# A change to a kernel

A Trainium2 kernel in raw Bass. Each change is traced through the code before it is run; then its result is given, and at the end why.

## The inputs

From the reference program:

~~~python
kernel_name = 'mk_adj_ffn_d1_adj_r2_9f2adb'
~~~

The reference program's inputs, by name, type and shape:

~~~text
x: float32 [2048, 512]
adj: float32 [2048, 2048]
L0_gnn_W_seq: float32 [512, 512]
L0_gnn_a1: float32 [32]
L0_gnn_a2: float32 [32]
L0_gnn_W_out: float32 [512, 512]
L0_gnn_b_out: float32 [512]
L0_ffn_proj: float32 [512, 16]
L0_ffn_C1: float32 [16, 256]
L0_ffn_Win1: float32 [513, 256]
L0_ffn_Wout1: float32 [2048, 256]
L0_ffn_C2: float32 [16, 256]
L0_ffn_Win2: float32 [2049, 256]
L0_ffn_Wout2: float32 [512, 256]
~~~

## The kernel

This version passes the check below. Parts that the changes do not touch are left out, as marked.

~~~python
from contextlib import ExitStack
import concourse.bass as bass
from concourse import mybir
F32 = mybir.dt.float32
F32R = mybir.dt.float32r
BF16 = mybir.dt.bfloat16
F8 = mybir.dt.float8e4
I8 = mybir.dt.int8
I32 = mybir.dt.int32
ALU = mybir.AluOpType
ACT = mybir.ActivationFunctionType
AX = mybir.AxisListType
P = 128
def gat_ffn(nc, x, adj_t, w_seq, a1, a2, w_out, b_out, proj, c1, win1, wout1_t, c2, win2, wout2_t, out):
    N, D = x.shape
    DH = a1.shape[0]
    H = D // DH
    T = N // P
    KD = D // P
    E, R = c1.shape
    KR = R // P
    O = win2.shape[0] - 1
    KO = O // P
    C = 4
    CT = N // C
    EPS = 1e-5
    EDGE = 8.0
    DV = DH + 1
# ... lines 29 to 34 left out
    BANKS = 8
# ... lines 36 to 45 left out
    with ExitStack() as ctx:
        def sem(name):
            return ctx.enter_context(nc.semaphore(name))
        psum = [ctx.enter_context(nc.psum_tensor(f"bank{b}", [P, 512], F32)) for b in range(BANKS)]
# ... lines 50 to 52 left out
        def place(name, shape, dt=F32, over=None):
            size = size_of[dt]
            for n in shape[1:]:
                size *= n
            size = -(-size // 32) * 32
            offset = at[0] if over is None else over
            if over is None:
                at[0] += size
            assert offset + size <= SBUF_END, (name, offset + size - SBUF_END)
            return nc.alloc_sbuf_tensor_at(name, shape, dt, offset=offset)
        ident = place("ident", [P, P])
        ROWS_AT = at[0]
        rows = place("rows", [P, T, D])
        x_rows = rows
        hidden = rows
# ... lines 68 to 83 left out
        sums = place("sums", [P, T, 2, DV])
        scaled = place("scaled", [P, T, 2, DH])
# ... lines 86 to 88 left out
        scale_n = place("scale_n", [P, T, 2])
        at[0] = SETUP_AT
        w_seq_sb = place("w_seq_sb", [P, KD, D])
        a12 = place("a12", [P, 2, DH])
        wa = place("wa", [P, KD, 2 * H])
        wa_prod = place("wa_prod", [P, 2, KD, D])
        adj_stage = place("adj_stage", [P, 2, N])
        xn = [place(f"xn{i}", [P, D]) for i in range(2)]
        xn_t = [place(f"xn_t{i}", [P, KD, P]) for i in range(2)]
        s1_t = place("s1_t", [H, N])
        stats = place("stats", [P, T, 6])
        mean_var = place("mean_var", [P, T, 2])
        std = place("std", [P, T])
        rstd = place("rstd", [P, T])
# ... lines 103 to 119 stand in the diff
        stage = [place(f"stage{i}", [P, PIECE]) for i in range(2)]
        W_OUT_AT = at[0]
        w_out_hi = place("w_out_hi", [P, KD, D], F32R)
        w_out_lo = place("w_out_lo", [P, KD, D], F32R)
        b_hi = place("b_hi", [1, D], F32R)
        b_lo = place("b_lo", [1, D], F32R)
        ones = place("ones", [1, P], F32R)
# ... lines 127 to 136 stand in the diff
        x2 = place("x2", [P, T, D])
        win1_hi = place("win1_hi", [P, KD, R], F32R)
        win1_lo = place("win1_lo", [P, KD, R], F32R)
        wout1_hi = place("wout1_hi", [P, KR, O], F32R)
        wout1_lo = place("wout1_lo", [P, KR, O], F32R)
        win2_hi = place("win2_hi", [P, KO, R], F32R)
        win2_lo = place("win2_lo", [P, KO, R], F32R)
        a_all = place("a_all", [P, T, 3 * E], F32R)
        u_sb = place("u_sb", [P, T, E])
        c_hl = place("c_hl", [3 * E, 2, R], F32R)
# ... lines 147 to 153 stand in the diff
        rstd2 = place("rstd2", [P, T])
        WORK_AT = at[0]
        hq = [place(f"hq{i}", [P, D]) for i in range(2)]
        h_hi = [place(f"h_hi{i}", [P, KD, P], F32R) for i in range(2)]
        h_lo = [place(f"h_lo{i}", [P, KD, P], F32R) for i in range(2)]
        y_exp = place("y_exp", [P, 2, D])
# ... lines 160 to 165 stand in the diff
        out_rows = place("out_rows", [P, 2, D], F32, STAGE_AT + 4 * KR * CT)
        at[0] = WORK_AT
        z_tmp = place("z_tmp", [P, KR, CT])
        z2_hi = place("z2_hi", [P, KR, CT], F32R)
        z2_lo = place("z2_lo", [P, KR, CT], F32R)
        h_full = [place(f"h_full{i}", [P, CT]) for i in range(2)]
        hr_hi = [place(f"hr_hi{i}", [P, CT], F32R) for i in range(HR)]
        hr_lo = [place(f"hr_lo{i}", [P, CT], F32R) for i in range(HR)]
        a_t = place("a_t", [3 * E, CT], F32R, W_OUT_AT + 8 * KD * D)
# ... lines 175 to 196 left out
        def stage_of(n):
            hi = pieces[n][1]
# ... lines 199 to 233 left out
        scale_ready = sem("scale_ready")
        scaled_ready = sem("scaled_ready")
        head_done = sem("head_done")
# ... lines 237 to 240 left out
        small_ready = sem("small_ready")
        hq_in = [sem(f"hq_in{i}") for i in range(2)]
        h_turned = sem("h_turned")
# ... lines 244 to 255 left out
        xn2_ready = sem("xn2_ready")
        xn2_turned = sem("xn2_turned")
        xn2_hi_ready = sem("xn2_hi_ready")
        xn2_lo_ready = sem("xn2_lo_ready")
        u_done = sem("u_done")
        u_ready = sem("u_ready")
        z1_pre_done = sem("z1_pre_done")
# ... lines 263 to 277 left out
        z1_hi_ready = sem("z1_hi_ready")
        z1_ready = sem("z1_ready")
# ... lines 280 to 295 left out
        def _(sp):
            for i in range(2):
                sp.sem_inc(out_saved[i], 16)
# ... lines 299 to 305 left out
            with sp.Fori(1, T // 2) as tp:
                for i in range(2):
                    sp.wait_ge(edges_ready, 2 * tp + i - 1)
                    sp.sem_inc(sp_passed_waits)
# ... lines 310 to 321 left out
            with sp.Fori(1, H // 2) as hp:
                for i in range(2):
                    sp.wait_ge(neg_cut, SIGNS + T * (2 * hp + i - 1))
                    sp.sem_inc(sp_passed_waits)
# ... lines 326 to 333 left out
            sp.wait_ge(vals_ready, H)
            for n in range(W_OUT_PIECES):
                load_piece(n)
            sp.dma_start(proj_sb[:], proj.rearrange("(k p) n -> p k n", p=P)).then_inc(small_in, 16)
# ... lines 338 to 340 left out
            sp.wait_ge(neg_cut, SIGNS + T * H)
            sp.wait_ge(pos_dve, N_PDVE * H)
            sp.wait_ge(pos_pool, N_POOL * H)
            for q in range(2):
                sp.dma_start(x2[:, q * TQ:(q + 1) * TQ, :], x_view[:, q * TQ:(q + 1) * TQ, :]).then_inc(x2_in[q], 16)
            sp.wait_ge(head_done, ONE + H)
            def load_hidden(tp):
                for i in range(2):
                    if tp > 0:
                        sp.wait_ge(h_turned, 2 * tp + i - 1)
                    sp.dma_start(hq[i][:], hidden[:, 2 * tp + i, :]).then_inc(hq_in[i], 16)
            load_hidden(0)
            for s in range(3):
                sp.dma_start(c_raw[s * E:(s + 1) * E, 0, :], c1).then_inc(small_in, 16)
                sp.dma_start(c_raw[s * E:(s + 1) * E, 1, :], c2).then_inc(small_in, 16)
            load_piece(W_OUT_PIECES)
            for tp in range(1, T // 2):
                load_hidden(tp)
                load_piece(W_OUT_PIECES + tp)
                if tp in (1, 2):
                    q = 1 + tp
                    sp.dma_start(x2[:, q * TQ:(q + 1) * TQ, :], x_view[:, q * TQ:(q + 1) * TQ, :]).then_inc(x2_in[q], 16)
            for n in range(W_OUT_PIECES + T // 2, len(pieces)):
                load_piece(n)
            with sp.Fori(0, T // 2) as tp:
                for i in range(2):
                    sp.wait_ge(o_ready, ONE + 2 * tp + i + 1)
                    sp.sem_inc(sp_passed_waits)
# ... lines 369 to 372 left out
        TPC = T // C
# ... lines 374 to 380 left out
        def _(pool):
            pool.sem_inc(head_done, ONE)
            nc.gpsimd.memset(ident[:], 1.0).then_inc(ident_ready, 1)
# ... lines 384 to 387 left out
            nc.gpsimd.partition_all_reduce(guard[:], smax[:], P, bass.bass_isa.ReduceOp.max).then_inc(guard_ready, 1)
            def cut_pos(h, j):
# ... lines 390 to 395 left out
                nc.gpsimd.tensor_tensor(m[:, 1, :].bitcast(I32), edges[:, j, :].bitcast(I32), m[:, 0, :].bitcast(I32),
                                        ALU.subtract).then_inc(pos_pool, 1)
            def combine(h):
                pool.wait_ge(scale_ready, h + 1)
                nc.gpsimd.tensor_tensor(scaled[:], sums[:, :, :, 0:DH], scale_n[:].unsqueeze(3).to_broadcast([P, T, 2, DH]),
                                        ALU.mult).then_inc(scaled_ready, 1)
                pool.wait_ge(scaled_ready, h + 1)
                nc.gpsimd.tensor_tensor(hidden[:, :, bass.ds(DH * h, DH)], scaled[:, :, 0, :], scaled[:, :, 1, :],
                                        ALU.add).then_inc(head_done, 1)
            def lo_piece(n):
                pool.wait_ge(w_hi_ready, n + 1)
                nc.gpsimd.tensor_tensor(pieces[n][2], stage_of(n), pieces[n][1].bitcast(F32), ALU.subtract)\
                    .then_inc(w_lo_ready, 1)
            def head(h, is_last):
                for j in range(GROUP, T):
                    cut_pos(h, j)
# ... lines 412 to 421 stand in the diff
            with pool.Fori(0, H - 1) as h:
                head(h, False)
            head(H - 1, True)
            nc.gpsimd.iota(k_int[:], pattern=[[1, E]], base=1, channel_multiplier=0).then_inc(k_ready, 1)
            for n in range(W_OUT_PIECES, len(pieces)):
                lo_piece(n)
            for c in range(C):
                pool.wait_ge(a_ready, (c * TPC) // TH + 1)
                if c > 0:
                    pool.wait_ge(a_turned, c)
                nc.gpsimd.tensor_copy(a_col[:], a_all[:, c * TPC:(c + 1) * TPC, :].bitcast(F32)).then_inc(a_col_ready, 1)
        @block.scalar
        def _(act):
            act.sem_inc(seq_ready, ONE)
            act.sem_inc(gate2_ready, ONE)
            act.sem_inc(h_full_ready, ONE)
            act.wait_ge(dve_step, T + 1 + T)
            nc.scalar.activation(std[:], mean_var[:, :, 1], ACT.Sqrt).then_inc(std_ready, 1)
            def copy_xn_t(t, i):
                act.wait_ge(xn_turned, t + 1)
                act.wait_ge(proj_done, t + 1)
                nc.scalar.activation(xn_t[i][:].rearrange("p k n -> p (k n)"), psum[i][:, :], ACT.Copy).then_inc(xn_t_ready, 1)
            def adj_tile(tp, i):
                act.wait_ge(adj_in[i], 16 * tp + 16)
                nc.scalar.activation(edges[:, bass.ds(2 * tp + i, 1), :].rearrange("p a n -> p (a n)"), adj_stage[:, i, :],
                                     ACT.Copy, scale=EDGE).then_inc(edges_ready, 1)
# ... lines 448 to 467 left out
            def sign(h, i, j):
# ... lines 469 to 471 left out
                nc.scalar.activation(signs[:, j % SIGNS, :], s1_bc[i][:], ACT.Sign,
                                     bias=s12[:, j, bass.ds(H + h, 1)]).then_inc(signs_act, 1)
# ... lines 474 to 488 left out
            wait_s1(H // 2 - 1, 1)
            def hi_piece(n):
                act.wait_ge(piece_in[n % 2], 16 * (n // 2 + 1))
                nc.scalar.activation(pieces[n][1], stage_of(n), ACT.Copy).then_inc(w_hi_ready, 1)
            for j in range(T):
                sign(H - 1, 1, j)
                if j >= T - W_OUT_PIECES:
                    hi_piece(j - (T - W_OUT_PIECES))
            def copy_h_hi(t, i):
                act.wait_ge(h_turned, t + 1)
                act.wait_ge(y_done, t + 1)
                nc.scalar.activation(flat_kn(h_hi[i][:]), psum[i][:, :], ACT.Copy).then_inc(h_hi_ready, 1)
            def exp_y(t, i):
                act.wait_ge(y_done, 2 + t + 1)
                act.wait_ge(x2_ready, t + 1)
# ... lines 504 to 531 stand in the diff
                    act.wait_ge(z1_pre_done, KR * q + k + 1)
                    nc.scalar.activation(z1_pre[:, q, k, :], psum[6][:, :], ACT.Copy).then_inc(z1_pre_ready, 1)
            def ent_root(half, which):
                if which == 0:
                    act.wait_ge(var_ready, half + 1)
                    nc.scalar.activation(col["std"][:], col["var"][:], ACT.Sqrt).then_inc(var_std_ready, 1)
                else:
                    act.wait_ge(delta_ready, half + 1)
                    nc.scalar.activation(ent["root"][:], ent["msq"][:], ACT.Sqrt).then_inc(root_ready, 1)
            act.sem_inc(y_low_ready, 2)
# ... lines 542 to 557 stand in the diff
                n += 1
            def copy_a_t(c):
                act.wait_ge(a_turned, c + 1)
                nc.scalar.activation(a_t[:], psum[0][0:3 * E, :], ACT.Copy).then_inc(a_t_ready, 1)
            def chunk(c, first, is_last):
                for o in range(KO):
# ... lines 564 to 566 left out
                    nc.scalar.activation(h_full[o % 2][:], psum[1 + o % 3][:, :], ACT.Gelu).then_inc(h_full_ready, 1)
                    if o in GATE2_AT:
# ... lines 569 to 572 left out
                        nc.scalar.activation(gate2[:, k, :], psum[0][:, :], ACT.Copy).then_inc(gate2_ready, 1)
# ... lines 574 to 583 left out
        def _(dve):
            dve.sem_inc(s12_ready, ONE)
            steps = [0]
            def step(instruction):
                steps[0] += 1
                instruction.then_inc(dve_step, 1)
                dve.wait_ge(dve_step, steps[0])
            for q in range(4):
                dve.wait_ge(x_in[q], 16)
                with dve.Fori(q * TQ, (q + 1) * TQ) as t:
                    nc.vector.bn_stats(stats[:, bass.ds(t, 1), :].rearrange("p a s -> p (a s)"),
                                       x_rows[:, bass.ds(t, 1), :].rearrange("p a s -> p (a s)")).then_inc(dve_step, 1)
# ... lines 596 to 610 left out
            for s in range(2):
                nc.vector.tensor_reduce(wa[:, :, s * H:(s + 1) * H], wa_prod[:, s].rearrange("p k (h d) -> p k h d", d=DH),
                                        AX.X, ALU.add).then_inc(wa_ready, 1)
            def norm(t, i):
                nc.vector.tensor_scalar(xn[i][:], x_rows[:, bass.ds(t, 1), :].rearrange("p a s -> p (a s)"),
                                        mean_var[:, bass.ds(t, 1), 0:1].rearrange("p a s -> p (a s)"),
                                        rstd[:, bass.ds(t, 1)], ALU.subtract, ALU.mult).then_inc(xn_ready, 1)
            def evict_scores(t, i):
# ... lines 619 to 621 left out
                nc.vector.tensor_copy(s1_t[:, bass.ds(P * t, P)], psum[6 + i][0:H, 0:P]).then_inc(s12_ready, 1)
# ... lines 623 to 634 left out
            nc.vector.tensor_scalar(neg_s2[:], s2_all, -1.0, None, ALU.mult).then_inc(shifted_ready, 1)
            dve.wait_ge(guard_ready, 1)
            guard_bc = guard[:].unsqueeze(1).to_broadcast([P, T, H])
            nc.vector.tensor_tensor(shifted[:, 0], s2_all, guard_bc, ALU.subtract).then_inc(shifted_ready, 1)
# ... lines 639 to 642 left out
            SPLIT, SCALE = 5, 3
            def split_values(h, i, base):
# ... lines 645 to 649 left out
                nc.vector.tensor_tensor(
                    weighted[:, :, :, 0:DH], seq[:, :, bass.ds(DH * h, DH)].unsqueeze(2).to_broadcast([P, T, 2, DH]),
                    wt.unsqueeze(3).to_broadcast([P, T, 2, DH]), ALU.mult).then_inc(dve_step, 1)
                nc.vector.tensor_copy(weighted[:, :, :, DH], wt).then_inc(dve_step, 1)
# ... lines 654 to 656 left out
                nc.vector.tensor_tensor(r, w, v[:, :, 0, :], ALU.subtract).then_inc(dve_step, 1)
# ... lines 658 to 660 left out
                nc.vector.tensor_tensor(v[:, :, 2, :], r, v[:, :, 1, :], ALU.subtract).then_inc(vals_ready, 1)
# ... lines 662 to 678 left out
            def empty_banks(h, base):
                dve.wait_ge(head_done, ONE + h)
                for b in range(BANKS):
                    dve.wait_ge(bank_passed, BANKS * (2 + NG * h + NG - 1) + b + 1)
                    nc.vector.tensor_reduce(
                        sums[:, b * Q_PER_BANK:(b + 1) * Q_PER_BANK].rearrange("p q s d -> p (q s) d"),
                        psum[b][:, 0:2 * Q_PER_BANK * SIDE].rearrange("p (g a d) -> p g d a", a=PART, d=DV),
                        AX.X, ALU.add).then_inc(bank_free, 1)
                dve.wait_ge(bank_free, BANKS * (h + 2))
                rs = row_scale[:, :, bass.ds(h, 1), :].rearrange("p t a s -> p t (a s)")
                nc.vector.tensor_tensor(den2[:], sums[:, :, :, DH], rs, ALU.mult).then_inc(dve_step, 1)
                dve.wait_ge(dve_step, base + 1)
                nc.vector.tensor_reduce(den[:], den2[:], AX.X, ALU.add).then_inc(dve_step, 1)
# ... lines 692 to 694 left out
                nc.vector.tensor_tensor(scale_n[:], rs, rden[:].unsqueeze(2).to_broadcast([P, T, 2]), ALU.mult)\
                    .then_inc(scale_ready, 1)
            def wait_s1(hp, i):
                dve.wait_ge(s1_in[i], 16 * hp + 16)
            dve.sem_inc(neg_cut, SIGNS)
            dve.sem_inc(bank_free, BANKS)
# ... lines 701 to 707 left out
            def head(h, hp_next, i, is_last):
# ... lines 709 to 714 left out
                if not is_last:
# ... lines 716 to 718 left out
                empty_banks(h, SETUP_STEPS + SPLIT + (SPLIT + SCALE) * h + (0 if is_last else SPLIT))
            def split_next(h, i):
                dve.wait_ge(bank_passed, BANKS * (NG * h + 2))
                split_values(h + 1, 1 - i, SETUP_STEPS + SPLIT + (SPLIT + SCALE) * h)
            with dve.Fori(0, H // 2 - 1) as hp:
                for i in range(2):
# ... lines 725 to 740 stand in the diff
                dve.wait_ge(h_hi_ready, t + 1)
                nc.vector.tensor_tensor(flat_kn(h_lo[i][:]), psum[i][:, :], flat_kn(h_hi[i][:]).bitcast(F32), ALU.subtract)\
                    .then_inc(h_lo_ready, 1)
            def add_x(t, i):
                row = x2[:, bass.ds(t, 1), :].rearrange("p a s -> p (a s)")
                dve.wait_ge(y_low_ready, 2 + t + 1)
                dve.wait_ge(x2_ready, t + 1)
                nc.vector.scalar_tensor_tensor(out=x_plus[:, i, :], in0=psum[2 + i][:, :], scalar=0.0, in1=row,
                                               op0=ALU.max, op1=ALU.add).then_inc(x_plus_ready, 1)
                dve.wait_ge(y_exp_ready, t + 1)
                dve.wait_ge(x_plus_ready, 2 + t + 1)
                nc.vector.scalar_tensor_tensor(out=row, in0=y_exp[:, i, :], scalar=-1.0, in1=x_plus[:, i, :],
# ... lines 753 to 794 stand in the diff
            def step(instruction):
                ent_steps[0] += 1
                instruction.then_inc(ent_step, 1)
                dve.wait_ge(ent_step, ent_steps[0])
            def over_e(a):
                return a.unsqueeze(2).to_broadcast([P, TH, E])
            def over_t(a):
                return a.unsqueeze(1).to_broadcast([P, TH, E])
            def ent_constants():
                dve.wait_ge(k_ready, 1)
                step(nc.vector.tensor_copy(k_row[:], k_int[:]))
                step(nc.vector.memset(keep[:], 1.0))
                step(nc.vector.reciprocal(inv_k[:], k_row[:]))
                step(nc.vector.memset(keep[:, :, 0:1], 0.0))
            def ent_norm(half):
                dve.wait_ge(u_ready, TH // TPC * (half + 1))
                u = u_sb[:, half * TH:(half + 1) * TH, :]
                step(nc.vector.tensor_reduce(col["sum"][:], u, AX.X, ALU.add))
                step(nc.vector.tensor_scalar(col["mean"][:], col["sum"][:], 1.0 / E, None, ALU.mult))
                step(nc.vector.tensor_tensor(e["z"], u, over_e(col["mean"][:]), ALU.subtract))
                step(nc.vector.tensor_tensor(e["sq"], e["z"], e["z"], ALU.mult))
                step(nc.vector.tensor_reduce(col["sum"][:], e["sq"], AX.X, ALU.add))
                nc.vector.tensor_scalar(col["var"][:], col["sum"][:], 1.0 / E, EPS, ALU.mult, ALU.add).then_inc(var_ready, 1)
            def ent_sort(half):
# ... lines 819 to 833 left out
                step(nc.vector.tensor_tensor(e["sorted2"], e["sorted"], e["sorted"], ALU.mult))
                kf = keep[:].rearrange("p t e -> p (t e)")
                step(nc.vector.tensor_tensor_scan(flat["cum"], kf, flat["sorted"], 0.0, ALU.mult, ALU.add))
                step(nc.vector.tensor_tensor_scan(flat["cum2"], kf, flat["sorted2"], 0.0, ALU.mult, ALU.add))
                step(nc.vector.tensor_tensor(e["mean"], e["cum"], over_t(inv_k[:]), ALU.mult))
                step(nc.vector.tensor_tensor(e["msq"], e["cum2"], over_t(inv_k[:]), ALU.mult))
                step(nc.vector.tensor_tensor(e["cum"], e["mean"], e["mean"], ALU.mult))
                step(nc.vector.tensor_tensor(e["msq"], e["msq"], e["cum"], ALU.subtract))
                step(nc.vector.tensor_tensor(e["msq"], over_t(inv_k[:]), e["msq"], ALU.subtract))
                nc.vector.tensor_scalar(e["msq"], e["msq"], 0.0, None, ALU.max).then_inc(delta_ready, 1)
            def ent_values(half):
                dve.wait_ge(root_ready, half + 1)
                step(nc.vector.tensor_tensor(e["tau"], e["mean"], e["root"], ALU.subtract))
                step(nc.vector.tensor_tensor(e["sq"], e["tau"], e["sorted"], ALU.is_le))
                step(nc.vector.tensor_reduce(col["support"][:], e["sq"], AX.X, ALU.add))
                step(nc.vector.tensor_tensor(e["pick"], over_t(k_row[:]), over_e(col["support"][:]), ALU.is_equal))
                step(nc.vector.tensor_tensor(e["pick"], e["pick"], e["tau"], ALU.mult))
                step(nc.vector.tensor_reduce(col["tau"][:], e["pick"], AX.X, ALU.add))
                step(nc.vector.tensor_tensor(e["z"], e["z"], over_e(col["tau"][:]), ALU.subtract))
                step(nc.vector.tensor_scalar(e["z"], e["z"], 0.0, None, ALU.max))
                step(nc.vector.tensor_tensor(e["a"], e["z"], e["z"], ALU.mult))
                a = a_all[:, half * TH:(half + 1) * TH, :]
                step(nc.vector.tensor_copy(a[:, :, 0:E], e["a"]))
                step(nc.vector.tensor_copy(a[:, :, 2 * E:3 * E], e["a"]))
                nc.vector.tensor_tensor(a[:, :, E:2 * E], e["a"], a[:, :, 0:E].bitcast(F32), ALU.subtract).then_inc(a_ready, 1)
# ... lines 859 to 885 stand in the diff
                for k in range(KR):
                    nc.vector.scalar_tensor_tensor(out=z_tmp[:, k, :], in0=psum[4 + k][:, :], scalar=bias2[:, k:k + 1],
                                                   in1=gate2[:, k, :], op0=ALU.add, op1=ALU.mult).then_inc(z2_tmp_ready, 1)
            def split_z2(c):
                dve.wait_ge(z2_tmp_ready, ONE + KR * (c + 1))
                dve.wait_ge(o_done, ONE + TPC * c)
                nc.vector.tensor_copy(z2_hi[:], z_tmp[:]).then_inc(z2_hi_ready, 1)
                dve.wait_ge(z2_hi_ready, c + 1)
                nc.vector.tensor_tensor(z2_lo[:], z_tmp[:], z2_hi[:].bitcast(F32), ALU.subtract).then_inc(z2_ready, 1)
            def rows_out(c, t):
                n = TPC * c + t
                dve.wait_ge(o_done, ONE + n + 1)
                dve.wait_ge(out_saved[t % 2], 16 + 16 * ((TPC // 2) * c + t // 2))
                nc.vector.tensor_tensor(out_rows[:, t % 2, :], psum[6 + t % 2][:, :],
                                        x2[:, bass.ds(n, 1), :].rearrange("p a s -> p (a s)"), ALU.add).then_inc(o_ready, 1)
# ... lines 901 to 908 left out
            def chunk(c, first, is_last):
                if not first:
                    dve.wait_ge(z1_ready, c + 1)
                    start_z2(c - 1)
                for o in range(KO):
# ... lines 914 to 920 left out
                    if o in GATE1_AT and not is_last:
                        k = GATE1_AT[o]
                        if k == 0:
                            dve.wait_ge(z1_ready, c + 1)
# ... lines 925 to 929 left out
            dve.sem_inc(h_split, 2)
            dve.sem_inc(z2_tmp_ready, ONE)
            dve.sem_inc(o_ready, ONE)
            dve.wait_ge(z1_pre_ready, KR * C)
# ... lines 934 to 945 left out
        def _(pe):
            mm = nc.tensor.matmul
# ... lines 948 to 961 left out
            pe.sem_inc(proj_done, 2)
# ... lines 963 to 978 left out
            def group(h, i, g):
# ... lines 980 to 987 left out
                for b in range(BANKS):
                    if g == 0:
                        pe.wait_ge(bank_free, BANKS * h + b + 1)
                    if g == 0 or b == 0:
                        pe.sem_inc(pe_passed_waits)
# ... lines 993 to 1001 left out
            pe.sem_inc(bank_passed, 2 * BANKS)
# ... lines 1003 to 1007 left out
            HI_LO = ((0, 0), (1, 0), (0, 1))
            def turn_h(t, i, saved):
                pe.wait_ge(hq_in[i], saved)
                pe.wait_ge(h_lo_ready, t + 1)
                for k in range(KD):
                    m = nc.tensor.transpose(psum[i][:, k * P:(k + 1) * P], hq[i][:, k * P:(k + 1) * P], ident[:])
                m.then_inc(h_turned, 1)
            def out_project(t, i):
                pe.wait_ge(h_lo_ready, 2 + t + 1)
                pe.wait_ge(x_plus_ready, t + 1)
                left, right = (h_hi[i], h_lo[i]), (w_out_hi, w_out_lo)
                for k in range(KD):
                    for l, r in HI_LO:
# ... lines 1021 to 1080 stand in the diff
                for t in range(TPC):
                    m = nc.tensor.transpose(psum[0][0:3 * E, t * P:(t + 1) * P], a_col[:, t, :], ident[:])
                m.then_inc(a_turned, 1)
            def gate(which, r, done):
                mm(psum[0][:, :], c_hl[:, which, r * P:(r + 1) * P], a_t[:], start=True, stop=True).then_inc(done, 1)
            def gate1(c, r):
# ... lines 1087 to 1091 left out
            def final(c, t):
                pe.wait_ge(z2_ready, c + 1)
                pe.wait_ge(o_ready, ONE + TPC * c + max(t - 1, 0))
                left, right = (z2_hi, z2_lo), (wout2_hi, wout2_lo)
                for k in range(KR):
                    for l, s in HI_LO:
                        m = mm(psum[6 + t % 2][:, :], left[l][:, k, t * P:(t + 1) * P], right[s][:, k, :],
# ... lines 1099 to 1105 stand in the diff
                    pe.wait_ge(h_full_ready, ONE + KO * c + max(o - 2, 0))
                    if first and o % (PIECE // P) == 0:
                        pe.wait_ge(w_lo_ready, WIN1_PIECES + KR * (o // (PIECE // P) + 1))
                    pe.sem_inc(pe_passed_waits)
                    left = (wout1_hi, wout1_lo)
                    for k in range(KR):
                        for l, s in HI_LO:
                            m = mm(psum[1 + o % 3][:, :], left[l][:, k, o * P:(o + 1) * P], z1[s][:, k, :],
# ... lines 1114 to 1148 left out
            pe.sem_inc(h_used, HR)
            pe.sem_inc(o_done, ONE)
# ... lines 1151 to 1180 left out
~~~

## The check

Each version is built for the chip and then run in the instruction-level simulator with its race detector on. The run must end, and the outputs must be finite and agree with the reference within bounds. A version can fail by a data race, a semaphore race, a deadlock, NaN or inf, wrong values, a read of memory that it has not written, or a refusal by the build. The simulator fills memory that was never written with NaN and refuses most reads of bytes that still belong to an earlier tile. The race detector takes semaphore waits and drains, with what follows from them, as order. Queue order serves between TensorE's matmuls and transposes, except in the row-tile case below; on another engine it does not order a compute instruction's write after an earlier compute instruction's read, whatever the distance. It also counts as data races, when nothing orders them, two engines on one PSUM bank and 32-partition quadrant, reads included; two matmuls from different row tiles of one tiling mode into one bank and quadrant; and two Pool instructions in which different Q7 cores both read or both write the same 16 partitions, the cores being counted from each operand's start partition. A wait on an engine's compute instruction covers its earlier compute instructions. Most reads of SBUF or PSUM bytes last written under another tensor's name are refused, padding included.

## Change 1, to the kernel above

~~~diff
--- before.py
+++ after.py
@@ -103,17 +103,12 @@
         smax = place("smax", [P, H])
         shifted = place("shifted", [P, 3, T, H])
         HALF = KR * CT
-        z1_pre = place("z1_pre", [P, C, 2, HALF], F32, ROWS_AT)[:, :, 0, :].rearrange("p c (k n) -> p c k n", k=KR)
-        z1_lo = place("z1_lo", [P, C, 2, HALF], F32R, ROWS_AT)[:, :, 0, :].rearrange("p c (k n) -> p c k n", k=KR)
-        z1_hi = place("z1_hi", [P, C, 2, HALF], F32R, ROWS_AT)[:, :, 1, :].rearrange("p c (k n) -> p c k n", k=KR)
-        xn2_lo = place("xn2_lo", [P, C, 2, HALF], F32R, ROWS_AT)[:, 0:KD // KR, 1, :]\
-            .rearrange("p c (k n) -> p c k n", k=KR)
-        TH = T // 2
-        ENT = 4 * TH * E
-        ent_names = ("z", "sq", "rest", "sorted", "sorted2", "cum", "cum2", "mean",
-                     "msq", "root", "tau", "pick", "a")
-        ent = {n: place(f"ent_{n}", [P, TH, E], F32, ROWS_AT + 8 * HALF * (2 + i // 8) + 4 * HALF + ENT * (i % 8))
-               for i, n in enumerate(ent_names)}
+        xn2_lo = place("xn2_lo", [P, KD, CT], F32R, ROWS_AT)
+        z1_pre = place("z1_pre", [P, C, KR, CT], F32, ROWS_AT + 2 * 4 * HALF)
+        z1_eighths = place("z1_parts", [P, 2 * C, HALF], F32R, ROWS_AT)
+        def z1_parts(c):
+            first = 0 if isinstance(c, int) and c == 0 else 9 - 3 * c
+            return [z1_eighths[:, bass.ds(first + part, 1), :].rearrange("p a n -> p (a n)") for part in range(2)]
         at[0] = SEQ_AT
         STAGE_AT = at[0]
         PIECE = 2 * D
@@ -127,10 +122,9 @@
         wout2_hi = place("wout2_hi", [P, KR, D], F32R, W_OUT_AT)
         wout2_lo = place("wout2_lo", [P, KR, D], F32R, W_OUT_AT + 4 * KR * D)
         proj_sb = place("proj_sb", [P, KD, E])
-        proj_hl = place("proj_hl", [P, KD, 2, E], F32R)
         bias1 = place("bias1", [P, KR])
         bias2 = place("bias2", [P, KR])
-        keep = place("keep", [P, TH, E])
+        keep = place("keep", [P, T // 2, E])
         c_raw = place("c_raw", [3 * E, 2, R])
         assert at[0] <= EDGES_AT
         at[0] = EDGES_AT
@@ -147,7 +141,7 @@
         k_int = place("k_int", [P, E], I32)
         k_row = place("k_row", [P, E])
         inv_k = place("inv_k", [P, E])
-        col = {n: place(f"col_{n}", [P, TH]) for n in ("sum", "mean", "var", "std", "rstd", "max", "support", "tau")}
+        col = {n: place(f"col_{n}", [P, T // 2]) for n in ("sum", "mean", "var", "std", "rstd", "max", "support", "tau")}
         stats2 = place("stats2", [P, T, 6])
         mean_var2 = place("mean_var2", [P, T, 2])
         std2 = place("std2", [P, T])
@@ -160,6 +154,11 @@
         x_plus = place("x_plus", [P, 2, D])
         xn2 = [place(f"xn2_{i}", [P, D]) for i in range(2)]
         xn2_hi = place("xn2_hi", [P, KD, CT], F32R)
+        TH = T // 2
+        ENT = 4 * TH * E
+        ent_names = ("z", "sq", "rest", "sorted", "sorted2", "cum", "cum2", "mean",
+                     "msq", "root", "tau", "pick", "a")
+        ent = {n: place(f"ent_{n}", [P, TH, E], F32, WORK_AT + 4 * KR * CT + ENT * i) for i, n in enumerate(ent_names)}
         HR = 4
         a_col = place("a_col", [P, T // C, 3 * E], F32, W_OUT_AT + 8 * KD * D + 4 * CT)
         gate2 = place("gate2", [P, KR, CT], F32, STAGE_AT)
@@ -412,10 +411,10 @@
                 if is_last:
                     for n in range(W_OUT_PIECES):
                         lo_piece(n)
-                if not is_last:
+                else:
                     for j in range(GROUP):
                         cut_pos(h + 1, j)
-                combine(h)
+                    combine(h)
             pool.wait_ge(edges_ready, T)
             for j in range(GROUP):
                 cut_pos(0, j)
@@ -504,28 +503,35 @@
                 nc.scalar.activation(y_exp[:, i, :], psum[2 + i][:, :], ACT.Relu, scale=-1.0).then_inc(y_low_ready, 1)
                 act.wait_ge(y_low_ready, 2 + t + 1)
                 nc.scalar.activation(y_exp[:, i, :], y_exp[:, i, :], ACT.Exp, scale=-1.0).then_inc(y_exp_ready, 1)
+            def copy_xn2_hi(n, i, column):
+                act.wait_ge(xn2_turned, 2 + n + 1)
+                nc.scalar.activation(xn2_hi[:, :, bass.ds(column, P)], psum[4 + i][:, :].rearrange("p (k n) -> p k n", k=KD),
+                                     ACT.Copy).then_inc(xn2_hi_ready, 1)
             def project_quarter(q):
                 with act.Fori(q * TPC // 2, (q + 1) * TPC // 2 - (q == C - 1)) as tp:
                     for i in range(2):
-                        copy_h_hi(2 * tp + i + 1, 1 - i)
-                        exp_y(2 * tp + i, i)
+                        t = 2 * tp + i
+                        copy_h_hi(t + 1, 1 - i)
+                        exp_y(t, i)
+                        if q > 0:
+                            copy_xn2_hi(t - TPC, i, P * (t - q * TPC))
                 if q == C - 1:
                     copy_h_hi(T - 1, 1)
-                    exp_y(T - 2, 0)
-                    exp_y(T - 1, 1)
-            def norm_quarter(q):
+                    for i in range(2):
+                        exp_y(T - 2 + i, i)
+                        copy_xn2_hi(T - 2 + i - TPC, i, P * (TPC - 2 + i))
+            def deviation(q):
                 act.wait_ge(var2_ready, q + 1)
                 ts = slice(q * TPC, (q + 1) * TPC)
                 nc.scalar.activation(std2[:, ts], mean_var2[:, ts, 1], ACT.Sqrt).then_inc(std2_ready, 1)
-                if q > 0:
-                    act.wait_ge(z1_pre_done, KR * q)
+            def norm_quarter(q):
                 for t in range(TPC):
-                    act.wait_ge(xn2_turned, 2 + q * TPC + t + 1)
-                    nc.scalar.activation(xn2_hi[:, :, t * P:(t + 1) * P], psum[4 + t % 2][:, :].rearrange("p (k n) -> p k n", k=KD),
-                                         ACT.Copy).then_inc(xn2_hi_ready, 1)
+                    copy_xn2_hi(q * TPC + t, t % 2, t * P)
             def z1_pre_quarter(q):
                 for k in range(KR):
                     if k == 1:
+                        if q == C - 1:
+                            ent_root(0, 1)
                         act.wait_ge(u_done, q + 1)
                         nc.scalar.activation(u_sb[:, q * TPC:(q + 1) * TPC, :].rearrange("p t e -> p (t e)"),
                                              psum[7][:, 0:TPC * E], ACT.Copy).then_inc(u_ready, 1)
@@ -542,16 +548,16 @@
             copy_h_hi(0, 0)
             n = W_OUT_PIECES
             for q in range(C):
+                if q > 1:
+                    z1_pre_quarter(q - 2)
                 project_quarter(q)
+                deviation(q)
                 for _ in range(2):
                     hi_piece(n)
                     n += 1
-                if q >= 1:
-                    norm_quarter(q - 1)
-                    z1_pre_quarter(q - 1)
+            z1_pre_quarter(C - 2)
+            norm_quarter(C - 1)
             ent_root(0, 0)
-            ent_root(0, 1)
-            norm_quarter(C - 1)
             z1_pre_quarter(C - 1)
             while n < len(pieces):
                 hi_piece(n)
@@ -725,16 +731,18 @@
                     head(2 * hp + i, hp + i, i, False)
             head(H - 2, H // 2 - 1, 0, False)
             head(H - 1, 0, 1, True)
-            steps[0] += (SPLIT + SCALE) * H
+            dve.wait_ge(scale_ready, H)
+            nc.vector.tensor_tensor(scaled[:], sums[:, :, :, 0:DH], scale_n[:].unsqueeze(3).to_broadcast([P, T, 2, DH]),
+                                    ALU.mult).then_inc(scaled_ready, 1)
+            dve.wait_ge(scaled_ready, H)
+            nc.vector.tensor_tensor(hidden[:, :, DH * (H - 1):DH * H], scaled[:, :, 0, :], scaled[:, :, 1, :], ALU.add)\
+                .then_inc(head_done, 1)
             dve.wait_ge(head_done, ONE + H)
             nc.vector.memset(ones[:].bitcast(F32), 1.0).then_inc(small_ready, 1)
             def small_parts():
                 dve.wait_ge(small_in, SMALL_LOADS)
-                nc.vector.tensor_copy(proj_hl[:, :, 0, :], proj_sb[:]).then_inc(small_ready, 1)
                 nc.vector.tensor_copy(c_hl[:], c_raw[:]).then_inc(small_ready, 1)
-                dve.wait_ge(small_ready, 3)
-                nc.vector.tensor_tensor(proj_hl[:, :, 1, :], proj_sb[:], proj_hl[:, :, 0, :].bitcast(F32), ALU.subtract)\
-                    .then_inc(small_ready, 1)
+                dve.wait_ge(small_ready, 2)
                 nc.vector.tensor_tensor(c_hl[2 * E:3 * E], c_raw[2 * E:3 * E], c_hl[2 * E:3 * E].bitcast(F32), ALU.subtract)\
                     .then_inc(small_ready, 1)
             def cut_h_lo(t, i):
@@ -753,42 +761,44 @@
                                                op0=ALU.add, op1=ALU.add).then_inc(x2_ready, 1)
                 dve.wait_ge(x2_ready, 2 + t + 1)
                 nc.vector.bn_stats(stats2[:, bass.ds(t, 1), :].rearrange("p a s -> p (a s)"), row).then_inc(stats2_ready, 1)
+            def norm(n, i):
+                dve.wait_ge(xn2_turned, n + 1)
+                nc.vector.tensor_scalar(xn2[i][:], x2[:, bass.ds(n, 1), :].rearrange("p a s -> p (a s)"),
+                                        mean_var2[:, bass.ds(n, 1), 0:1].rearrange("p a s -> p (a s)"),
+                                        rstd2[:, bass.ds(n, 1)], ALU.subtract, ALU.mult).then_inc(xn2_ready, 1)
+            def cut_xn2_lo(n, i, column):
+                dve.wait_ge(xn2_hi_ready, n + 1)
+                nc.vector.tensor_tensor(
+                    xn2_lo[:, :, bass.ds(column, P)], psum[4 + i][:, :].rearrange("p (k n) -> p k n", k=KD),
+                    xn2_hi[:, :, bass.ds(column, P)].bitcast(F32), ALU.subtract)\
+                    .then_inc(xn2_lo_ready, 1)
             def project_quarter(q):
                 dve.wait_ge(x2_in[q], 16)
                 with dve.Fori(q * TPC // 2, (q + 1) * TPC // 2 - (q == C - 1)) as tp:
                     for i in range(2):
-                        cut_h_lo(2 * tp + i + 1, 1 - i)
-                        add_x(2 * tp + i, i)
+                        t = 2 * tp + i
+                        cut_h_lo(t + 1, 1 - i)
+                        if q > 0:
+                            norm(t - TPC, i)
+                        add_x(t, i)
+                        if q > 0:
+                            cut_xn2_lo(t - TPC, i, P * (t - q * TPC))
                 if q == C - 1:
                     cut_h_lo(T - 1, 1)
-                    add_x(T - 2, 0)
-                    add_x(T - 1, 1)
+                    for i in range(2):
+                        norm(T - 2 + i - TPC, i)
+                        add_x(T - 2 + i, i)
+                        cut_xn2_lo(T - 2 + i - TPC, i, P * (TPC - 2 + i))
+            def moments(q):
                 dve.wait_ge(stats2_ready, (q + 1) * TPC)
                 for t in range(q * TPC, (q + 1) * TPC):
                     nc.vector.bn_aggr(mean_var2[:, t, :], stats2[:, t, :]).then_inc(mean_var2_ready, 1)
                 dve.wait_ge(mean_var2_ready, (q + 1) * TPC)
                 ts = slice(q * TPC, (q + 1) * TPC)
                 nc.vector.tensor_scalar(mean_var2[:, ts, 1], mean_var2[:, ts, 1], EPS, None, ALU.add).then_inc(var2_ready, 1)
-            def norm_quarter(q):
-                ts = slice(q * TPC, (q + 1) * TPC)
                 dve.wait_ge(std2_ready, q + 1)
                 nc.vector.reciprocal(rstd2[:, ts], std2[:, ts]).then_inc(rstd2_ready, 1)
                 dve.wait_ge(rstd2_ready, q + 1)
-                def norm(t):
-                    n = q * TPC + t
-                    dve.wait_ge(xn2_turned, n + 1)
-                    nc.vector.tensor_scalar(xn2[t % 2][:], x2[:, n, :], mean_var2[:, n, 0:1], rstd2[:, n:n + 1],
-                                            ALU.subtract, ALU.mult).then_inc(xn2_ready, 1)
-                norm(0)
-                for t in range(TPC):
-                    if t + 1 < TPC:
-                        norm(t + 1)
-                    n = q * TPC + t
-                    dve.wait_ge(xn2_hi_ready, n + 1)
-                    nc.vector.tensor_tensor(
-                        xn2_lo[:, :, :, t * P:(t + 1) * P], psum[4 + t % 2][:, :].rearrange("p (c k n) -> p c k n", k=KR, n=P),
-                        xn2_hi[:, :, t * P:(t + 1) * P].bitcast(F32).rearrange("p (c k) n -> p c k n", k=KR), ALU.subtract)\
-                        .then_inc(xn2_lo_ready, 1)
             e = {n: v[:] for n, v in ent.items()}
             flat = {n: v[:].rearrange("p t e -> p (t e)") for n, v in ent.items()}
             ent_steps = [0]
@@ -859,27 +869,33 @@
             dve.sem_inc(x_plus_ready, 2)
             dve.sem_inc(x2_ready, 2)
             cut_h_lo(0, 0)
-            project_quarter(0)
-            small_parts()
-            for q in range(1, C):
+            for q in range(C):
                 project_quarter(q)
-                norm_quarter(q - 1)
-            ent_constants()
+                moments(q)
+                if q == 0:
+                    small_parts()
+                    ent_constants()
+            last = (C - 1) * TPC
+            for i in range(2):
+                norm(last + i, i)
             ent_norm(0)
+            for t in range(2, TPC + 2):
+                cut_xn2_lo(last + t - 2, t % 2, (t - 2) * P)
+                if t < TPC:
+                    norm(last + t, t % 2)
             ent_sort(0)
             ent_values(0)
-            norm_quarter(C - 1)
             def start_z1(c, k):
                 dve.wait_ge(gate1_done, KR * c + k + 1)
                 nc.vector.scalar_tensor_tensor(out=z_tmp[:, k, :], in0=z1_pre[:, bass.ds(c, 1), k, :].rearrange("p a n -> p (a n)"),
                                                scalar=bias1[:, k:k + 1], in1=psum[0][:, :],
                                                op0=ALU.add, op1=ALU.mult).then_inc(z1_tmp_ready, 1)
             def split_z1(c):
-                hi, lo = (z[:, bass.ds(c, 1), :, :].rearrange("p a k n -> p (a k) n") for z in (z1_hi, z1_lo))
+                hi, lo = z1_parts(c)
                 dve.wait_ge(z1_tmp_ready, KR * (c + 1))
-                nc.vector.tensor_copy(hi, z_tmp[:]).then_inc(z1_hi_ready, 1)
+                nc.vector.tensor_copy(hi, z_tmp[:].rearrange("p k n -> p (k n)")).then_inc(z1_hi_ready, 1)
                 dve.wait_ge(z1_hi_ready, c + 1)
-                nc.vector.tensor_tensor(lo, z_tmp[:], hi.bitcast(F32), ALU.subtract).then_inc(z1_ready, 1)
+                nc.vector.tensor_tensor(lo, z_tmp[:].rearrange("p k n -> p (k n)"), hi.bitcast(F32), ALU.subtract).then_inc(z1_ready, 1)
             def start_z2(c):
                 dve.wait_ge(gate2_ready, ONE + KR * (c + 1))
                 dve.wait_ge(h_used, HR + KO * (c + 1))
@@ -1021,60 +1037,67 @@
                         mm(psum[2 + i][:, :], left[l][:, k, :], right[r][:, k, :], start=(k == 0 and l == r), stop=False)
                 mm(psum[2 + i][:, :], ones[:], b_hi[:], start=False, stop=False)
                 mm(psum[2 + i][:, :], ones[:], b_lo[:], start=False, stop=True).then_inc(y_done, 1)
+            def turn_xn2(n, i):
+                pe.wait_ge(xn2_ready, n + 1)
+                pe.wait_ge(xn2_lo_ready, n + 1)
+                for k in range(KD):
+                    m = nc.tensor.transpose(psum[4 + i][:, k * P:(k + 1) * P], xn2[i][:, k * P:(k + 1) * P], ident[:])
+                m.then_inc(xn2_turned, 1)
             def project_quarter(q):
                 with pe.Fori(q * TPC // 2, (q + 1) * TPC // 2 - (q == C - 1)) as tp:
                     for i in range(2):
-                        turn_h(2 * tp + i + 1, 1 - i, 16 * (tp + i) + 16)
-                        out_project(2 * tp + i, i)
+                        t = 2 * tp + i
+                        turn_h(t + 1, 1 - i, 16 * (tp + i) + 16)
+                        out_project(t, i)
+                        if q > 0:
+                            turn_xn2(t - TPC, i)
                 if q == C - 1:
                     turn_h(T - 1, 1, 16 * (T // 2))
-                    out_project(T - 2, 0)
-                    out_project(T - 1, 1)
+                    for i in range(2):
+                        out_project(T - 2 + i, i)
+                        turn_xn2(T - 2 + i - TPC, i)
             def z1_pre_part(q, r):
                 left, right = (win1_hi, win1_lo), (xn2_hi, xn2_lo)
                 if KR * q + r > 0:
                     pe.wait_ge(z1_pre_ready, KR * q + r)
                 for k in range(KD):
                     for l, s in HI_LO:
-                        rhs = xn2_lo[:, k // KR, k % KR, :] if s else xn2_hi[:, k, :]
+                        rhs = (xn2_hi, xn2_lo)[s][:, k, :]
                         m = mm(psum[6][:, :], left[l][:, k, r * P:(r + 1) * P], rhs, start=(k == 0 and l == s),
                                stop=(k == KD - 1 and s == 1))
                 m.then_inc(z1_pre_done, 1)
-            def norm_quarter(q):
-                for t in range(TPC):
-                    n = q * TPC + t
-                    pe.wait_ge(xn2_ready, n + 1)
-                    if n >= 2:
-                        pe.wait_ge(xn2_lo_ready, n - 1)
-                    for k in range(KD):
-                        m = nc.tensor.transpose(psum[4 + t % 2][:, k * P:(k + 1) * P], xn2[t % 2][:, k * P:(k + 1) * P], ident[:])
-                    m.then_inc(xn2_turned, 1)
-                pe.wait_ge(xn2_lo_ready, (q + 1) * TPC)
+            def first_factor(q):
+                pe.wait_ge(xn2_lo_ready, 2 + (q + 1) * TPC)
                 pe.wait_ge(w_lo_ready, WIN1_PIECES)
                 z1_pre_part(q, 0)
                 if q > 0:
                     pe.wait_ge(u_ready, q)
                 for t in range(TPC):
+                    column = slice(t * P, (t + 1) * P)
                     for k in range(KD):
-                        for l, s in HI_LO:
-                            lhs = xn2_lo[:, k // KR, k % KR, t * P:(t + 1) * P] if l else xn2_hi[:, k, t * P:(t + 1) * P]
-                            m = mm(psum[7][:, t * E:(t + 1) * E], lhs, proj_hl[:, k, s, :], start=(k == 0 and l == s),
-                                   stop=(k == KD - 1 and s == 1))
+                        mm(psum[7][:, t * E:(t + 1) * E], xn2_hi[:, k, column].bitcast(F32), proj_sb[:, k, :],
+                           start=(k == 0), stop=False)
+                        m = mm(psum[7][:, t * E:(t + 1) * E], xn2_lo[:, k, column].bitcast(F32), proj_sb[:, k, :],
+                               start=False, stop=(k == KD - 1))
                 m.then_inc(u_done, 1)
                 z1_pre_part(q, 1)
             pe.sem_inc(h_lo_ready, 2)
             pe.sem_inc(y_done, 2)
             pe.sem_inc(xn2_turned, 2)
+            pe.sem_inc(xn2_lo_ready, 2)
             pe.wait_ge(bank_free, BANKS * (H + 1))
             turn_h(0, 0, 16)
             pe.wait_ge(w_lo_ready, W_OUT_PIECES)
             pe.wait_ge(small_ready, 1)
-            project_quarter(0)
-            pe.wait_ge(small_ready, 5)
-            for q in range(1, C):
+            for q in range(C):
                 project_quarter(q)
-                norm_quarter(q - 1)
-            norm_quarter(C - 1)
+                if q == 0:
+                    pe.wait_ge(small_ready, 3)
+                else:
+                    first_factor(q - 1)
+            for t in range(TPC):
+                turn_xn2((C - 1) * TPC + t, t % 2)
+            first_factor(C - 1)
             def turn_a(c):
                 pe.wait_ge(a_col_ready, c + 1)
                 pe.sem_inc(pe_passed_waits)
@@ -1099,7 +1122,7 @@
                                start=(k == 0 and l == s), stop=(k == KR - 1 and s == 1))
                 m.then_inc(o_done, 1)
             def chunk(c, first, is_last):
-                z1 = [z[:, bass.ds(c, 1), :, :].rearrange("p a k n -> p (a k) n") for z in (z1_hi, z1_lo)]
+                z1 = [part.rearrange("p (k n) -> p k n", k=KR) for part in z1_parts(c)]
                 def up(o):
                     if o == 0:
                         pe.wait_ge(z1_ready, c + 1)
~~~

### Trace

**Step 1. Hunks, in order.**
- Placement: `xn2_lo` becomes `[P, KD, CT]` at `ROWS_AT`. `z1_pre` becomes `[P, C, KR, CT]` at `ROWS_AT + 8*HALF`. z1 hi/lo become slots of `z1_eighths`. `ent` leaves the rows area.
- `proj_hl` is removed; `keep` and `col` use `T // 2`.
- `ent` goes to `WORK_AT + 4*KR*CT`.
- Pool `head`: the last head no longer calls `combine`.
- ACT: `copy_xn2_hi` is folded into `project_quarter`; `deviation` is new; the z1_pre quarters and `ent_root(0, *)` move.
- DVE: the last head's combine; `small_ready` falls from 5 to 3; `norm` and `cut_xn2_lo` join the loop; `moments` absorbs the reciprocal; the ent order changes; `z1_parts` is used.
- PE: `turn_xn2` joins the loop, `xn2_lo_ready` is pre-incremented by 2, `first_factor` uses fp32 projection matmuls, and z1 views change.

**Step 2. Sizes.** One 512-column bank takes KD transposes, so KD=4 and D=512. CT=512 gives N=2048, T=16, TPC=4. Banks 4+k then 6 suggest KR=2. HALF=1024 floats, one eighth=4096 bytes, and rows=32768 bytes=eight eighths. `xn2_lo` takes eighths 0–1, and `z1_pre` takes 2–5. The new layout ends exactly inside rows.

**Step 3. Does `xn2_lo` or `z1_pre` overwrite hidden rows not yet loaded?** Row t is 2048 bytes, so `xn2_lo` covers rows 0–3. Its first write is at t=4. Before it, DVE runs `cut_h_lo(5)`, which waits on `h_hi_ready`; ACT waited on `h_turned`, and PE on `hq_in`, so rows 0–5 have been loaded. `z1_pre(0)` covers rows 4–5 and is written after ACT's `project_quarter(1)`, which copied h up to 8. `z1_pre(1)` covers rows 6–7 after h 12. The rest come after every load. No overwrite.

**Step 4. z1 slots.** `9 - 3 * c` gives slots 6,7 for c=1, slots 3,4 for c=2 and slots 0,1 for c=3; c=0 takes 0,1.
- c=0 covers `xn2_lo`: PE read it before `gate1(0)`, and `start_z1` waits on `gate1_done`.
- c=2 covers `z1_pre(1)` and `z1_pre(2)`: `dve.wait_ge(z1_tmp_ready, KR * (c + 1))` covers both reads.
- c=3 covers chunk 0's z1: its gate matmul is queued after chunk 0's `up` matmuls, and matmuls complete in program order, as the Trainium skill's page TensorE: Matmul & The Clock Gate states.

If the loop variable is symbolic, `9 - 3 * c` needs an integer minus an expression; nothing printed shows that form refused.

**Step 5. Last combine.** Pool's scaled count ends at H-1. DVE waits on `scale_ready` H, multiplies, raises `scaled_ready` to H and adds into hidden, raising `head_done` to ONE+H. Is `scaled` still being read by Pool? `empty_banks(H-1)` waits `head_done` ONE+H-1, so Pool's additions are done. DVE and SP then wait ONE+H. The count agrees.

**Step 6. Loop handshakes, t=4 (q=1, n=0, i=0).** DVE `norm(0)` waits `xn2_turned` 1, met by the pre-increment of 2. PE runs `out_project(4)`, then `turn_xn2(0)`: `xn2_ready` 1, `xn2_lo_ready` 1 (prefilled). ACT `exp_y(4)`, then `copy_xn2_hi` waits 3. DVE `add_x(4)`, then the cut waits `xn2_hi_ready` 1. No cycle: `add_x` needs only `out_project`, which precedes the turn.
At n=2, PE waits `xn2_lo_ready` 3, so cut 0 has left bank 4. ACT and DVE on one bank are kept apart by `xn2_hi_ready`.
The last quarter runs tp=6 (t=12,13, n=8,9), then the tail t=14,15, n=10,11, columns 256 and 384. Counts stay exact.

**Step 7. Does quarter q+1 overwrite `xn2_hi` while PE reads q?** ACT runs `z1_pre_quarter(0)` before `project_quarter(2)`. It waits `z1_pre_done` 2, PE's final step of `first_factor(0)`, after the u matmuls. `xn2_lo` follows through `xn2_hi_ready`. Likewise `z1_pre_quarter(2)` precedes `norm_quarter(3)`. Ordered.

**Step 8. Deadlock at the end?** DVE: `moments(3)` gets `std2_ready` 4 directly after ACT's project. `norm(12)`, `norm(13)`; `ent_norm(0)` waits `u_ready` 2, given by ACT's `z1_pre_quarter(1)` earlier. Cut 12, norm 14, cut 13, norm 15, cuts 14 and 15. ACT's copies 12–15 need just these, then `ent_root(0, 0)`. PE's `first_factor(3)` waits `xn2_lo_ready` 18. `ent_root(0, 1)` at k==1 waits `delta_ready` from `ent_sort(0)`, which needs only the earlier root. No cycle.
Weights: before `z1_pre_quarter(0)` ACT has issued four `hi_piece` calls after the first `W_OUT_PIECES`, and SP's hidden loads run ahead of each stage wait as far as project needs. Whether `WIN1_PIECES` lies within those four is left out; win1 is 1024 floats per partition, one piece.

**Step 9. `small_ready`.** Memset 1, c_hl copy 2, subtraction 3; PE waits 3. `proj_sb` now feeds PE directly, and DVE's wait on `SMALL_LOADS` precedes the last two of those increments. Both matmul operands are F32, so the pair is consistent. Each bank-7 group finishes before the next start. `ent_constants` waits `k_ready`, and the Pool iota depends on nothing later.

**Step 10. `ent` in the work area.** With E=16 (`E, R = c1.shape`, and `L0_ffn_C1` is [16, 256]), ENT=512, so 13 buffers occupy work offsets 4096–10752: h_hi, h_lo[0] and the start of h_lo[1]. For `ent_norm(0)`: h_hi and h_lo were last read by `out_project(15)`, and `add_x(15)` waited `y_low_ready`, behind `y_done`. Half 0 is ordered.

**Step 11. `ent` half 1.** The same bytes hold z2_hi and part of z2_lo. ACT's Gelu writes h_full in chunk 0 once `z1_ready` 1 lets PE run. If half 1 runs before `split_z1(0)`, `z1_ready` orders everything. If after, Gelu still shares no byte with root or tau: h_full lies at 12288–16384. The placing call is in lines left out. Skipping z_tmp shows attention to this neighbourhood, though it also hints that z_tmp may be live alongside ent.

**Step 12. Weighing.** No printed line yields a deadlock, a stale read or a bad count. The riskiest access is ent in the work area; half 0 is closed by the `y_low_ready` wait, while the placing of half 1 is in lines left out. The forecast is a pass, with a data race in the work area as the main alternative.

Verdict before the run: it passes the check (chance of passing: 58 in 100).

### Result

The version passed the check.

## Why change 1 passed

A near version failed with a data race:

~~~text
RaceCondition: Single-core race (core 0)
WRITE(xn2_lo_98) without proper synchronization with prior op READ(rows_50) that updates hq_in0 to 64, but this WRITE only waited on hq_in0 >= 48. The prior op is SDMA packets on HWDGE queue of SP (qSPDynamicHW) engines 0,1,2,3,4,5,6,7,8,9,10,11,12,13,14,15 (#67 on engine 0).
Prior Instruction I-303 :  SP DMACopy wait:S[h_turned]>=5 out=[dt.float32@hq0_151_set:[[512, 128], [1, 512]]] in=[dt.float32@rows_50_set+3072:[[8192, 128], [1, 512]]] queue=qSPDynamicHW mode=Copy oob_is_err=True cce_op=AluOpType.bypass single_packet=False ant_dge_precooked=False  update:S[hq_in0]+=16
[cut]
~~~

From that version to this one (the hunks that bear on the fault; 7 others are left out):

~~~diff
--- before.py
+++ after.py
@@ -104,15 +104,10 @@
         shifted = place("shifted", [P, 3, T, H])
         HALF = KR * CT
-        z1_pre = place("z1_pre", [P, C, 2, HALF], F32, ROWS_AT)[:, :, 0, :].rearrange("p c (k n) -> p c k n", k=KR)
-        z1_lo = place("z1_lo", [P, C, 2, HALF], F32R, ROWS_AT)[:, :, 0, :].rearrange("p c (k n) -> p c k n", k=KR)
-        z1_hi = place("z1_hi", [P, C, 2, HALF], F32R, ROWS_AT)[:, :, 1, :].rearrange("p c (k n) -> p c k n", k=KR)
-        xn2_lo = place("xn2_lo", [P, C, 2, HALF], F32R, ROWS_AT)[:, 0:KD // KR, 1, :]\
-            .rearrange("p c (k n) -> p c k n", k=KR)
-        TH = T // 2
-        ENT = 4 * TH * E
-        ent_names = ("z", "sq", "rest", "sorted", "sorted2", "cum", "cum2", "mean",
-                     "msq", "root", "tau", "pick", "a")
-        ent = {n: place(f"ent_{n}", [P, TH, E], F32, ROWS_AT + 8 * HALF * (2 + i // 8) + 4 * HALF + ENT * (i % 8))
-               for i, n in enumerate(ent_names)}
+        xn2_lo = place("xn2_lo", [P, KD, CT], F32R, ROWS_AT)
+        z1_pre = place("z1_pre", [P, C, KR, CT], F32, ROWS_AT + 2 * 4 * HALF)
+        z1_eighths = place("z1_parts", [P, 2 * C, HALF], F32R, ROWS_AT)
+        def z1_parts(c):
+            first = 0 if isinstance(c, int) and c == 0 else 9 - 3 * c
+            return [z1_eighths[:, bass.ds(first + part, 1), :].rearrange("p a n -> p (a n)") for part in range(2)]
         at[0] = SEQ_AT
         STAGE_AT = at[0]
@@ -770,6 +770,6 @@
                 dve.wait_ge(xn2_hi_ready, n + 1)
                 nc.vector.tensor_tensor(
-                    xn2_lo[:, :, :, bass.ds(column, P)], psum[4 + i][:, :].rearrange("p (c k n) -> p c k n", k=KR, n=P),
-                    xn2_hi[:, :, bass.ds(column, P)].bitcast(F32).rearrange("p (c k) n -> p c k n", k=KR), ALU.subtract)\
+                    xn2_lo[:, :, bass.ds(column, P)], psum[4 + i][:, :].rearrange("p (k n) -> p k n", k=KD),
+                    xn2_hi[:, :, bass.ds(column, P)].bitcast(F32), ALU.subtract)\
                     .then_inc(xn2_lo_ready, 1)
             def project_quarter(q):
~~~

The easiest break is the first write of `xn2_lo` over hidden rows that SP has not yet loaded. `cut_xn2_lo` now runs inside `project_quarter(1)`, from t=4, where `cut_h_lo(t + 1, 1 - i)` has ordered only the loads of rows 0–5. The line that keeps it right is `xn2_lo = place("xn2_lo", [P, KD, CT], F32R, ROWS_AT)`: eighths 0–1, that is rows 0–3.

The near version already cut inside the loop but kept the old view, `[:, 0:KD // KR, 1, :]`. That is eighths 1 and 3, so rows 2–3 and 6–7. The message fits exactly: `rows_50_set+3072` is row 6 (3072/512), the fourth load on `hq_in0` (64), while the write had waited only for 48, rows 0, 2 and 4.

In the kernel before the change the same view was safe because `norm_quarter(q - 1)` followed `project_quarter(q)`, by which time rows up to 8 had been turned.

The new `z1_pre` lies on rows 4–11. Its first part is copied after ACT's `project_quarter(1)`, when rows up to 8 have been read. The deciding rule is the check's, shown in the message: a DVE write needs a semaphore wait that covers SP's earlier DMA read.

On a chip. No chip run of this version is shown, and a pass in the simulator leaves that open.

The trace in hindsight. Step 3 decided it: "rows 0–5 have been loaded" at the first cut, against a write to rows 0–3; the message's 48 against 64 confirms the count. The recount agrees for the z1 slots (6,7; 3,4; 0,1), `xn2_lo_ready` 18, `small_ready` 3 and the `ent` span 4096–10752.

Steps 8 and 11 rested partly on left-out lines. The pass settles, for the simulator, step 4's doubt about `9 - 3 * c` and step 8's weight pieces.

To carry over. When a write into reused memory moves earlier into a loop that is still draining the old contents by DMA, list the rows that its view covers, strided halves included, and compare the highest with the last load the writer has waited for at its first trip.
